# A change to a kernel

A Trainium2 kernel in raw Bass for eight cores. Each change is traced through the code before it is run; then its result is given, and at the end why.

## The reference

~~~python
import numpy as np
import jax
import jax.numpy as jnp
def _softmax(x, axis=-1):
    return jax.nn.softmax(x, axis=axis)
def _gelu(x):
    return jax.nn.gelu(x, approximate=True)
def _silu(x):
    return jax.nn.silu(x)
def _sigmoid(x):
    return jax.nn.sigmoid(x)
def _layernorm(x, axis=-1, eps=1e-5):
    m = jnp.mean(x, axis=axis, keepdims=True)
    v = jnp.var(x, axis=axis, keepdims=True)
    return (x - m) / jnp.sqrt(v + eps)
def _scatter_add(tgt, idx, src, axis=0):
    return tgt.at[idx].add(src)
def _segment_sum(src, seg, n):
    return jax.ops.segment_sum(src, seg, n)
kernel_name = 'mk_seq_preln_d1_jaxref_1024_ed0070'
def setup_inputs(seed: int = 0):
    np.random.seed(seed)
    _w = jnp.asarray
    def _L0_attn_setup():
        import jax, jax.numpy as jnp
        import numpy as np
        NUM_HEADS = 16
        USE_MASKING = True
        NEG_INF = -1000000000.0
        key = jax.random.key(seed)
        k1, k2 = jax.random.split(key)
        B, S, D = (2, 2048, 1024)
        x = jax.random.normal(k1, (B, S, D), dtype=jnp.float32)
        qkv_weights = jax.random.normal(k2, (D, 3 * D), dtype=jnp.float32) * (1.0 / np.sqrt(D))
        return {'x': x, 'qkv_weights': qkv_weights}
    _L0_attn_in = _L0_attn_setup()
    def _L0_ffn_setup():
        import jax, jax.numpy as jnp
        import numpy as np
        B, S, H = (2, 1024, 1024)
        DFF = 2048
        E = 8
        TOPK = 2
        def _expert_ffn(x, w1, b1, w2, b2, wg, bg, w3, b3):
            x1 = jnp.einsum('bsh,hf->bsf', x, w1) + b1
            x2 = jnp.einsum('bsh,hf->bsf', x, w2) + b2
            z = x1 * x2
            s = jax.nn.silu(jnp.einsum('bsf,fg->bsg', z, wg) + bg)
            return jnp.einsum('bsg,gh->bsh', s, w3) + b3
        key = jax.random.key(seed)
        ks = jax.random.split(key, 12)
        sc = 0.02
        return {'x': jax.random.normal(ks[0], (B, S, H), jnp.float32), 'gate_w': jax.random.normal(ks[1], (H, E), jnp.float32) * sc, 'gate_b': jnp.zeros((E,), jnp.float32), 'w1': jax.random.normal(ks[2], (E, H, DFF), jnp.float32) * sc, 'b1': jnp.zeros((E, DFF), jnp.float32), 'w2': jax.random.normal(ks[3], (E, H, DFF), jnp.float32) * sc, 'b2': jnp.zeros((E, DFF), jnp.float32), 'wg': jax.random.normal(ks[4], (E, DFF, DFF), jnp.float32) * sc, 'bg': jnp.zeros((E, DFF), jnp.float32), 'w3': jax.random.normal(ks[5], (E, DFF, H), jnp.float32) * sc, 'b3': jnp.zeros((E, H), jnp.float32)}
    _L0_ffn_in = _L0_ffn_setup()
    _d = {
        "L0_attn_x": _L0_attn_in["x"],
        "L0_attn_qkv_weights": _L0_attn_in["qkv_weights"],
        "L0_ffn_gate_w": _L0_ffn_in["gate_w"],
        "L0_ffn_gate_b": _L0_ffn_in["gate_b"],
        "L0_ffn_w1": _L0_ffn_in["w1"],
        "L0_ffn_b1": _L0_ffn_in["b1"],
        "L0_ffn_w2": _L0_ffn_in["w2"],
        "L0_ffn_b2": _L0_ffn_in["b2"],
        "L0_ffn_wg": _L0_ffn_in["wg"],
        "L0_ffn_bg": _L0_ffn_in["bg"],
        "L0_ffn_w3": _L0_ffn_in["w3"],
        "L0_ffn_b3": _L0_ffn_in["b3"],
    }
    _x0 = _d["L0_attn_x"]
    _d["L0_attn_x"] = jax.random.normal(jax.random.fold_in(jax.random.key(seed), 1), (4, 4096, 1024), dtype=_x0.dtype)
    del _x0
    return _d
def reference(L0_attn_x, L0_attn_qkv_weights, L0_ffn_gate_w, L0_ffn_gate_b, L0_ffn_w1, L0_ffn_b1, L0_ffn_w2, L0_ffn_b2, L0_ffn_wg, L0_ffn_bg, L0_ffn_w3, L0_ffn_b3):
    def _L0_attn_ref(x, qkv_weights):
        import jax, jax.numpy as jnp
        import numpy as np
        NUM_HEADS = 16
        USE_MASKING = True
        NEG_INF = -1000000000.0
        B, S, D = x.shape
        H = NUM_HEADS
        Dh = D // H
        qkv = jnp.einsum('bsd,de->bse', x, qkv_weights)
        qkv = qkv.reshape(-1, 3 * D)
        pre_q = qkv[:, 0 * D:1 * D].reshape(-1, S, H, Dh)
        pre_k = qkv[:, 1 * D:2 * D].reshape(-1, S, H, Dh)
        pre_v = qkv[:, 2 * D:3 * D].reshape(-1, S, H, Dh)
        q = jnp.transpose(pre_q, (0, 2, 1, 3)).reshape(-1, S, Dh)
        v = jnp.transpose(pre_v, (0, 2, 1, 3)).reshape(-1, S, Dh)
        k = jnp.transpose(pre_k, (0, 2, 3, 1)).reshape(-1, S, Dh)
        scale = jnp.asarray(np.sqrt(Dh), dtype=x.dtype)
        a = jnp.einsum('aib,ajb->aij', q, k) / scale
        if USE_MASKING:
            tril = jnp.tril(jnp.ones((S, S), dtype=x.dtype))[None]
            a = tril * a + NEG_INF * (1.0 - tril)
        a = jax.nn.softmax(a, axis=-1)
        heads = jnp.einsum('aij,ajb->aib', a, v)
        heads = heads.reshape(-1, H, S, Dh)
        heads = jnp.transpose(heads, (0, 2, 1, 3)).reshape(-1, S, D)
        return heads
    def _L0_ffn_ref(x, gate_w, gate_b, w1, b1, w2, b2, wg, bg, w3, b3):
        import jax, jax.numpy as jnp
        import numpy as np
        B, S, H = (2, 1024, 1024)
        DFF = 2048
        E = 8
        TOPK = 2
        def _expert_ffn(x, w1, b1, w2, b2, wg, bg, w3, b3):
            x1 = jnp.einsum('bsh,hf->bsf', x, w1) + b1
            x2 = jnp.einsum('bsh,hf->bsf', x, w2) + b2
            z = x1 * x2
            s = jax.nn.silu(jnp.einsum('bsf,fg->bsg', z, wg) + bg)
            return jnp.einsum('bsg,gh->bsh', s, w3) + b3
        logits = jnp.einsum('bsh,he->bse', x, gate_w) + gate_b
        topv, topi = jax.lax.top_k(logits, TOPK)
        probs = jax.nn.softmax(topv, axis=-1)
        out = jnp.zeros_like(x)
        for e in range(E):
            we = jnp.sum(probs * (topi == e), axis=-1)
            y = _expert_ffn(x, w1[e], b1[e], w2[e], b2[e], wg[e], bg[e], w3[e], b3[e])
            out = out + we[..., None] * y
        return out
    x = L0_attn_x
    x = x + _L0_attn_ref(_layernorm(x, axis=-1), L0_attn_qkv_weights)
    x = x + _L0_ffn_ref(_layernorm(x, axis=-1), L0_ffn_gate_w, L0_ffn_gate_b, L0_ffn_w1, L0_ffn_b1, L0_ffn_w2, L0_ffn_b2, L0_ffn_wg, L0_ffn_bg, L0_ffn_w3, L0_ffn_b3)
    return x
~~~

## The kernel

This version passes the check below. Parts that the changes do not touch are left out, as marked.

~~~python
import numpy as np
import ml_dtypes
import collections
from contextlib import ExitStack
import concourse.bass as bass
import concourse.mybir as mybir
from concourse.bass_utils import run_bass_kernel_spmd
F32 = mybir.dt.float32
BF16 = mybir.dt.bfloat16
I32 = mybir.dt.int32
AF = mybir.ActivationFunctionType
ALU = mybir.AluOpType
AX = mybir.AxisListType
B, S, D = 4, 4096, 1024
NH, DH = 16, 64
E, DFF = 8, 2048
NT = 16
NT_SEQ = 32
HC = 8
FC = DFF // 128
GC = DFF // 128
NEG = -1.0e9
NHP = NH // 2
NPB = 6
PLAG = 3
def attention_order():
    ev = []
    def put(time, kind, hp, a, h=0, b=0):
        ev.append((time, len(ev), kind, hp, a, h, b))
# ... lines 30 to 64 left out
    for _, _, kind, hp, a, h, b in ev:
        slot = before = None
# ... lines 67 to 74 left out
ORDER = attention_order()
TAKEN = {"K": "a_k", "Q": "a_q", "V": "v_v", "M": "v_m", "T": "v_t", "S": "a_p", "X": "v_x"}
TB = 256
NTT = TB // 128
CAP = 2048 // TB
NBLK = 4096 // TB + E - 1
NDYN = NBLK - E
NFIRST = 33
NCH = 20
CHUNK = 4096
CST = {}
_o = 0
for _n, _w in (("iota8", 8), ("kT", CAP), ("tri", 64), ("ib", NDYN), ("b1", E), ("icp", NCH), ("pcol", 1), ("slot", NBLK * NTT)):
    CST[_n] = (_o, _o + _w)
    _o += _w
NCST = _o
DX = D + 8
SEMS = (
# ... lines 93 to 100 left out
def build_program():
    nc = bass.Bass("TRN2", target_bir_lowering=False)
    din = {}
    din["x_seq"] = nc.dram_tensor("x_seq", [NT_SEQ, 128, D], F32, kind="ExternalInput").ap()
    din["wq"] = nc.dram_tensor("wq", [NHP * 128, D], F32, kind="ExternalInput").ap()
    din["wk"] = nc.dram_tensor("wk", [NHP // 2 * 128, 2 * D], F32, kind="ExternalInput").ap()
    din["wv"] = nc.dram_tensor("wv", [NHP // 2 * 128, 2 * D], F32, kind="ExternalInput").ap()
    din["gate_w"] = nc.dram_tensor("gate_w", [D, E], F32, kind="ExternalInput").ap()
    din["gate_b"] = nc.dram_tensor("gate_b", [1, E], F32, kind="ExternalInput").ap()
    din["wtab"] = nc.dram_tensor("wtab", [E * NCH * 128, CHUNK], F32, kind="ExternalInput").ap()
    din["btab"] = nc.dram_tensor("btab", [E * 128, 48], F32, kind="ExternalInput").ap()
    din["b3"] = nc.dram_tensor("b3", [E, D], F32, kind="ExternalInput").ap()
    din["cst"] = nc.dram_tensor("cst", [128, NCST], F32, kind="ExternalInput").ap()
    din["cbf"] = nc.dram_tensor("cbf", [128, 7 * 128], BF16, kind="ExternalInput").ap()
    din["ident_f"] = nc.dram_tensor("ident_f", [128, 128], F32, kind="ExternalInput").ap()
    out_hbm = nc.dram_tensor("out", [(NT + 1) * 128, D], F32, kind="ExternalOutput").ap()
    scr = {}
    scr["wq"] = nc.dram_tensor("scr_wq", [NHP * 128, D], BF16, kind="Internal").ap()
    scr["wk"] = nc.dram_tensor("scr_wk", [NHP // 2 * 128, 2 * D], BF16, kind="Internal").ap()
    scr["wv"] = nc.dram_tensor("scr_wv", [NHP // 2 * 128, 2 * D], BF16, kind="Internal").ap()
    scr["att"] = nc.dram_tensor("scr_att", [NT, 128, D], F32, kind="Internal").ap()
    scr["w"] = nc.dram_tensor("scr_w", [(E - 1) * NCH * 128, CHUNK], BF16, kind="Internal").ap()
    scr["b3"] = nc.dram_tensor("scr_b3", [E, D], BF16, kind="Internal").ap()
    scr["xd"] = nc.dram_tensor("scr_xd", [NBLK * TB, DX // 2], F32, kind="Internal").ap()
    with ExitStack() as ctx:
        sb = lambda n, s_, dt: ctx.enter_context(nc.sbuf_tensor(n, s_, dt))
        sm = {n: ctx.enter_context(nc.semaphore(n)) for n in SEMS}
        xst_sem = [ctx.enter_context(nc.semaphore(f"q_xst{j}")) for j in range(8)]
        wq_sem, wk_sem, wv_sem = (ctx.enter_context(nc.semaphore(f"q_w{j}")) for j in "qkv")
        qs_sem = [ctx.enter_context(nc.semaphore(f"q_qs{j}")) for j in range(2)]
        att_sem = [ctx.enter_context(nc.semaphore(f"q_att{j}")) for j in range(4)]
        xo_sem = [ctx.enter_context(nc.semaphore(f"q_xo{j}")) for j in range(NT // 4)]
        w_sem = [ctx.enter_context(nc.semaphore(f"g_w{c}")) for c in range(NCH)]
        ws_sem = [ctx.enter_context(nc.semaphore(f"q_ws{c}")) for c in range(NCH)]
        bs_sem = [ctx.enter_context(nc.semaphore(f"q_bs{j}")) for j in range(2)]
        b_sem = [ctx.enter_context(nc.semaphore(f"g_b{j}")) for j in range(2)]
        b3_sem = [ctx.enter_context(nc.semaphore(f"g_b3{j}")) for j in range(2)]
        y_sem = [ctx.enter_context(nc.semaphore(f"g_y{j}")) for j in range(NTT)]
# ... lines 139 to 153 left out
        asb = lambda n, s_, dt: actx.enter_context(nc.sbuf_tensor(n, s_, dt))
        aps = lambda n, s_, dt: actx.enter_context(nc.psum_tensor(n, s_, dt))
# ... lines 156 to 163 left out
        with ExitStack() as lctx:
            lsb = lambda n, s_, dt: lctx.enter_context(nc.sbuf_tensor(n, s_, dt))
# ... lines 166 to 170 left out
            psTR = [lctx.enter_context(nc.psum_tensor(f"psTR{j}", [128, 1024], BF16)) for j in range(4)]
        kT = [asb(f"kT{j}", [128, S], BF16) for j in range(4)]
# ... lines 173 to 176 left out
        att = [asb(f"att{j}", [128, 512], F32) for j in range(4)]
# ... lines 178 to 184 left out
        with ExitStack() as l2ctx:
            l2sb = lambda n, s_, dt: l2ctx.enter_context(nc.sbuf_tensor(n, s_, dt))
            l2ps = lambda n, s_, dt: l2ctx.enter_context(nc.psum_tensor(n, s_, dt))
# ... lines 188 to 191 left out
            x2 = l2sb("x2", [128, NT * D], F32)
            atl = [l2sb(f"atl{j}", [128, D], F32) for j in range(NT)]
# ... lines 194 to 202 left out
            pos = l2sb("pos", [128, NT * E], F32)
            top = l2sb("top", [128, 4 * NT], F32)
            cmpk = l2sb("cmpk", [128, 64], F32)
            cmpb = l2sb("cmpb", [128, NDYN * E], F32)
            e8 = l2sb("e8", [128, 4 * E], F32)
            eb = l2sb("eb", [128, 2 * NDYN], F32)
            far = l2sb("far", [128, NT * E], F32)
            psT2 = [l2ps(f"psT2{j}", [128, 1024], BF16) for j in range(2)]
            psG = [l2ps(f"psG{j}", [128, 512], F32) for j in range(2)]
            psR = l2ps("psR", [128, 512], F32)
            psN = l2ps("psN", [128, 512], F32)
        fsb = lambda n, s_, dt: ctx.enter_context(nc.sbuf_tensor(n, s_, dt))
# ... lines 215 to 224 left out
        bias = [fsb(f"bias{j}", [128, 48], F32) for j in range(2)]
        b3r = [fsb(f"b3r{j}", [2, D], BF16) for j in range(2)]
        with ExitStack() as wctx:
            wbuf = [wctx.enter_context(nc.sbuf_tensor(f"wbuf{c}", [128, CHUNK], BF16)) for c in range(NCH)]
        psA1 = [ctx.enter_context(nc.psum_tensor(f"psA1{j}", [128, 512], F32)) for j in range(2)]
        psA2 = [ctx.enter_context(nc.psum_tensor(f"psA2{j}", [128, 512], F32)) for j in range(2)]
        psB = [ctx.enter_context(nc.psum_tensor(f"psB{j}", [128, 512], F32)) for j in range(2)]
        psC = [ctx.enter_context(nc.psum_tensor(f"psC{j}", [128, 512], F32)) for j in range(2)]
        def cc(name):
            return cst[:, CST[name][0]:CST[name][1]]
        def te(buf):
            return buf[:, :].rearrange("p (t e) -> p t e", e=E)
        def per_tile(ap):
            return ap.rearrange("p (t o) -> p t o", o=1).broadcast_to([128, NT, E])
        def per_expert(ap, n):
            return ap.rearrange("p (o e) -> p o e", o=1).broadcast_to([128, n, E])
        def sync_program(q):
# ... lines 242 to 248 left out
            def load_q(hp):
                q.dma_start(out=wq_sl[:, :], in_=scr["wq"][hp * 128:(hp + 1) * 128, :]).then_inc(wq_sem, 16)
            def load_k(p2):
                q.dma_start(out=wk_sl[:, :], in_=scr["wk"][p2 * 128:(p2 + 1) * 128, :]).then_inc(wk_sem, 16)
            def load_v(p2):
                q.dma_start(out=wv_sl[:, :], in_=scr["wv"][p2 * 128:(p2 + 1) * 128, :]).then_inc(wv_sem, 16)
            def swap_q(hp):
                q.wait_ge(sm["a_q"], 4 * (hp + 1))
                buf = qT[hp % 2]
                for k in range(2):
                    q.dma_start(out=buf[64 * k:64 * k + 64, 2048:4096],
                                in_=buf[64 - 64 * k:128 - 64 * k, 0:2048]).then_inc(qs_sem[hp % 2], 16)
            def store_att(hp):
                for g in range(4):
                    n = hp * 4 + g
                    q.wait_ge(sm["v_x"], 2 * n + 2)
                    q.dma_start(out=scr["att"][4 * g:4 * g + 4, :, hp * 128:(hp + 1) * 128].rearrange("a p d -> p a d"),
                                in_=att[n % 4][:, :].rearrange("p (a d) -> p a d", a=4)).then_inc(att_sem[n % 4], 16)
# ... lines 267 to 286 left out
            for i in range(NT):
                q.dma_start(out=x2[:, i * D:(i + 1) * D], in_=din["x_seq"][2 * i]).then_inc(xo_sem[i // 4], 16)
                q.dma_start(out=atl[i][:, :], in_=scr["att"][i]).then_inc(xo_sem[i // 4], 16)
            for i in range(NT):
                q.wait_ge(sm["v_add"], i + 1)
                q.dma_start(out=out_hbm[i * 128:(i + 1) * 128, :], in_=x2[:, i * D:(i + 1) * D]).then_inc(sm["q_x2d"], 16)
            q.dma_start(out=out_hbm[NT * 128:, :], in_=x2[:, 0:D]).then_inc(sm["q_x2d"], 16)
            q.wait_ge(sm["g_xd"], 32 * 16)
            q.wait_ge(sm["q_x2d"], 16 * (NT + 1))
            def load_biases(e):
                q.dma_start(out=bias[e % 2][:, :], in_=din["btab"][e * 128:(e + 1) * 128, :]).then_inc(bs_sem[e % 2], 16)
                q.dma_start(out=b3r[e % 2][0:1, :], in_=scr["b3"][e:e + 1, :]).then_inc(bs_sem[e % 2], 16)
            def load_piece(e, c):
                q.wait_ge(sm["g_cast"], 16 * (5 * e + c // 4 + 2))
                r = (e * NCH + c) * 128
                q.dma_start(out=wbuf[c][:, :], in_=scr["w"][r:r + 128, :]).then_inc(ws_sem[c], 16)
            load_biases(0)
            for c in range(NCH):
                load_piece(0, c)
            for b in range(E - 1):
                if b + 1 < E:
                    if b:
                        q.wait_ge(sm["a_s"], GC * b)
                        q.wait_ge(sm["v_z"], FC * b)
                        q.wait_ge(sm["p_c"], 2 * NTT * b)
                    load_biases(b + 1)
                if b + 1 < E - 1:
                    for c in range(16):
                        if c < 8:
                            q.wait_ge(sm["p_a"], FC * b + 4 * (c // 2) + 4)
                        else:
                            q.wait_ge(sm["p_b"], GC * b + 2 * (c - 8) + 2)
                        load_piece(b + 1, c)
                if b + 1 < E - 1:
                    for hh in range(2):
                        for c in (16 + 2 * hh, 17 + 2 * hh):
                            q.wait_ge(sm["p_c"], 2 * NTT * b + NTT * (hh + 1))
                            load_piece(b + 1, c)
        def gpsimd_program(g):
            for buf, nm, sem in ((wk_sl, "wk", sm["g_wk0"]), (wq_sl, "wq", sm["g_wq0"]), (wv_sl, "wv", sm["g_wv0"])):
                g.dma_start(out=buf[:, :], in_=din[nm][0:128, :]).then_inc(sem, 16)
            g.dma_start(out=gb_sb[:, :], in_=din["gate_b"]).then_inc(sm["g_gate"], 16)
            g.dma_start(out=gw_sb[:, :].rearrange("p (c e) -> p c e", c=HC),
# ... lines 330 to 342 left out
            def cast(n):
                g.wait_ge(sm["g_cast"], 16 * (n + 1))
                g.dma_start(out=scr["w"][n * rows:(n + 1) * rows, :],
                            in_=din["wtab"][n * rows:(n + 1) * rows, :]).then_inc(sm["g_cast"], 16)
            def piece_free(b, c):
                if c < 8:
                    g.wait_ge(sm["p_a"], FC * (b - 1) + 4 * (c // 2) + 4)
                elif c < 16:
                    g.wait_ge(sm["p_b"], GC * (b - 1) + 2 * (c - 8) + 2)
                else:
                    g.wait_ge(sm["p_c"], 2 * NTT * (b - 1) + NTT * ((c - 16) // 2 + 1))
# ... lines 354 to 359 left out
            for i in range(NT):
                for dst in (dst1, dst2):
                    g.indirect_dma_start(out=scr["xd"], out_offset=bass.IndirectOffsetOnAxis(ap=dst[:, i:i + 1], axis=0),
                                         in_=xn2[:, i * DX // 2:(i + 1) * DX // 2], in_offset=None).then_inc(sm["g_xd"], 16)
            last_row = g.to_reg((E - 1) * NCH * 128 - 1)
            def add_rows(b):
                for tt in range(NTT):
                    if tt:
                        g.wait_ge(y_sem[tt - 1], 16 * (b + 1))
                    elif b:
                        g.wait_ge(y_sem[NTT - 1], 16 * b)
                    g.wait_ge(sm["v_y"], b * 2 * NTT + NTT + tt + 1)
                    g.indirect_dma_start(out=out_hbm,
                                         out_offset=bass.IndirectOffsetOnAxis(ap=trow[b % 2][:, tt:tt + 1], axis=0),
                                         in_=y_sb[:, tt * D:(tt + 1) * D], in_offset=None,
                                         compute_op=ALU.add).then_inc(y_sem[tt], 16)
            for b in range(E - 2):
                add_rows(b)
                if NFIRST + b < (E - 1) * NCH // 4:
                    cast(NFIRST + b)
            for c in range(NCH):
                piece_free(E - 1, c)
                r = ((E - 1) * NCH + c) * 128
                g.dma_start(out=wbuf[c][:, :], in_=din["wtab"][r:r + 128, :]).then_inc(w_sem[c], 16)
            add_rows(E - 2)
            g.wait_ge(sm["g_cast"], 16 * ((E - 1) * NCH // 4 + 1))
            for b in range(E, NBLK):
                j, d = b % 2, b - E
                g.wait_ge(sm["a_s"], GC * (b - 1))
                g.wait_ge(sm["v_z"], FC * (b - 1))
                g.wait_ge(sm["p_c"], 2 * NTT * (b - 1))
                g.indirect_dma_start(out=bias[j][:, :], out_offset=None, in_=din["btab"],
                                     in_offset=bass.IndirectOffsetOnAxis(ap=idxb[:, d:d + 1], axis=0)
                                     ).then_inc(b_sem[j], 16)
                g.indirect_dma_start(out=b3r[j][:, :], out_offset=None, in_=scr["b3"],
                                     in_offset=bass.IndirectOffsetOnAxis(ap=idx3[0:2, d:d + 1], axis=0)
                                     ).then_inc(b3_sem[j], 16)
                for c in range(NCH):
                    piece_free(b, c)
                    g.indirect_dma_start(out=wbuf[c][:, :], out_offset=None, in_=scr["w"],
                                         in_offset=bass.IndirectOffsetOnAxis(
                                             ap=idxw[:, d * NCH + c:d * NCH + c + 1], axis=0),
                                         bounds_check=last_row, oob_is_err=False
                                         ).then_inc(w_sem[c], 16)
                add_rows(b - 1)
            add_rows(NBLK - 1)
            for j in range(NTT):
                g.wait_ge(y_sem[j], 16 * NBLK)
        def tensor_program(t):
            t.wait_ge(sm["q_const"], 48)
# ... lines 410 to 545 left out
            def rows_back(b, tt):
                if tt == 0:
                    t.wait_ge(sm["q_xr"], 16 * (b + 1))
                if b >= 2:
                    t.wait_ge(sm["v_y"], (b - 1) * 2 * NTT)
                for hc in range(HC):
                    ins = t.transpose(psC[tt % 2][:, :].bitcast(BF16)[:, hc * 128:(hc + 1) * 128],
                                      xrowb[:, tt * DX + hc * 128: tt * DX + (hc + 1) * 128], ident_bf)
                ins.then_inc(sm["p_xt"], 1)
# ... lines 555 to 557 left out
            for b in range(NBLK):
                x = xT[b % 2]
                t.wait_ge(sm["v_xT2"], NTT * (b + 1))
                for f in range(FC):
                    j, m = f % 2, b * FC + f
                    if f % 4 == 0:
                        for c in (f // 2, f // 2 + 1):
                            t.wait_ge(ws_sem[c] if b < E - 1 else w_sem[c], 16 * (b + 1 if b < E - 1 else b + 2 - E))
                    if m >= 2:
                        t.wait_ge(sm["v_z"], m - 1)
                    for ps, wb in ((psA2, wbuf[f // 4 * 2 + 1]), (psA1, wbuf[f // 4 * 2])):
                        for hc in range(HC):
# ... lines 570 to 573 left out
                for gc in range(GC):
                    j, m = gc % 2, b * GC + gc
                    if gc % 2 == 0:
                        c = 8 + gc // 2
                        t.wait_ge(ws_sem[c] if b < E - 1 else w_sem[c], 16 * (b + 1 if b < E - 1 else b + 2 - E))
                    if m >= 2:
                        t.wait_ge(sm["a_s"], m - 1)
                    for f in range(FC):
                        if gc == 0:
# ... lines 583 to 591 left out
                if b < E:
                    t.wait_ge(bs_sem[b % 2], 32 * (b // 2 + 1))
                else:
                    t.wait_ge(b3_sem[b % 2], 16 * ((b - E) // 2 + 1))
                for m in range(2 * NTT):
# ... lines 597 to 602 left out
                    for gc in range(GC):
                        if gc % 8 == 0:
                            c = 16 + hh * 2 + gc // 8
                            t.wait_ge(ws_sem[c] if b < E - 1 else w_sem[c], 16 * (b + 1 if b < E - 1 else b + 2 - E))
                        if m == 0:
                            t.wait_ge(sm["a_s"], b * GC + gc + 1)
                        ins = t.matmul(psC[m % 2][:, :], s_sb[:, gc * TB + tt * 128:gc * TB + (tt + 1) * 128],
                                       wbuf[16 + hh * 2 + gc // 8][:, (gc % 8) * 512:(gc % 8 + 1) * 512],
                                       start=False, stop=(gc == GC - 1))
                    ins.then_inc(sm["p_c"], 1)
        def vector_program(v):
            own = [0]
            def step(ins):
                ins.then_inc(sm["v_self"], 1)
                own[0] += 1
            def settle():
                v.wait_ge(sm["v_self"], own[0])
            v.wait_ge(sm["q_const"], 48)
            v.tensor_scalar(zero_sb[:, D // 2:D // 2 + 1], cc("pcol"), float(NT * 128), None,
                            ALU.add).then_inc(sm["v_tok"], 1)
# ... lines 623 to 635 left out
            def scales(n4):
                v.wait_ge(sm["a_sd"], n4 + 1)
                step(v.reciprocal(sd1[n4 % 2][:, 4:8], sd1[n4 % 2][:, 0:4]))
                settle()
                v.scalar_tensor_tensor(sd1[n4 % 2][:, 8:12],
                                       mv[n4 % 2][:, :].rearrange("p (k o) -> p k o", o=2)[:, :, 0], -1.0,
                                       sd1[n4 % 2][:, 4:8], ALU.mult, ALU.mult).then_inc(sm["v_nb"], 1)
# ... lines 643 to 656 left out
            for kind, hp, a, h, b, slot, before in ORDER:
# ... lines 658 to 698 left out
                elif kind == "X":
# ... lines 700 to 707 left out
                    v.tensor_tensor(att[n4 % 4][:, :].rearrange("p (t h f) -> p t h f", h=2, f=64)[:, :, h, :],
                                    p3[:, :, h * 64:h * 64 + 64],
                                    r4.rearrange("p (t o) -> p t o", o=1).broadcast_to([128, 4, 64]),
                                    ALU.mult).then_inc(sm["v_x"], 1)
            def residual(i4):
                v.wait_ge(xo_sem[i4], 8 * 16)
                for i in range(4 * i4, 4 * i4 + 4):
                    v.scalar_tensor_tensor(x2[:, i * D:(i + 1) * D], x2[:, i * D:(i + 1) * D], 1.0, atl[i][:, :],
                                           ALU.mult, ALU.add, accum_out=sm1[:, i:i + 1]).then_inc(sm["v_add"], 1)
            def col(k, i4):
                return st2[:, k * NT + 4 * i4:k * NT + 4 * i4 + 4]
            settle()
# ... lines 720 to 750 left out
                step(v.scalar_tensor_tensor(te(cnd), te(oh), -8.0, per_expert(cc("iota8"), NT),
                                            ALU.mult, ALU.add))
# ... lines 753 to 761 left out
            step(v.tensor_tensor(tw[:, 0:NT], m1, m2, ALU.subtract))
            v.tensor_tensor(tw[:, NT:2 * NT], m2, m1, ALU.subtract).then_inc(sm["v_top"], 1)
            v.wait_ge(sm["p_rank"], 1)
            cnt, more, cend, base = (e8[:, k * E:(k + 1) * E] for k in range(4))
            rank = psR[:, 0:NT * E].rearrange("p (t e) -> p t e", e=E)
            step(v.tensor_copy(cnt, psN[:, 0:E]))
            step(v.tensor_scalar(te(far), rank, float(TB), None, ALU.is_ge))
            step(v.tensor_tensor(te(pos), rank, per_expert(cc("b1"), NT), ALU.add))
# ... lines 770 to 775 left out
            step(v.tensor_reduce(more, cmpk[:, 0:E * CAP].rearrange("p (e k) -> p e k", k=CAP), AX.X, ALU.add))
            settle()
            step(v.tensor_tensor(cmpk[:, 0:64].rearrange("p (e k) -> p e k", k=E), per_expert(more, E),
# ... lines 779 to 782 left out
            step(v.tensor_tensor(base, cend, more, ALU.subtract))
# ... lines 784 to 787 left out
            step(v.tensor_scalar(base, base, float(TB), float((E - 1) * TB), ALU.mult, ALU.add))
            step(v.tensor_reduce(eb[:, 0:NDYN], te(cmpb), AX.X, ALU.add))
            settle()
            step(v.tensor_tensor(base, base, cc("b1"), ALU.subtract))
            step(v.tensor_scalar(eb[:, 0:NDYN], eb[:, 0:NDYN], -1.0, float(E - 1), ALU.mult, ALU.add))
            settle()
            step(v.tensor_scalar(eb[:, 0:NDYN], eb[:, 0:NDYN], 0.0, None, ALU.max))
            settle()
            step(v.tensor_tensor(te(far), te(far), per_expert(base, NT), ALU.mult))
            settle()
            step(v.tensor_tensor(pos[:, :], pos[:, :], far[:, :], ALU.add))
# ... lines 799 to 801 left out
            step(v.tensor_scalar(idxb[:, :], eb[:, 0:NDYN], 128.0, cc("pcol"), ALU.mult, ALU.add))
# ... lines 803 to 805 left out
            step(v.tensor_scalar(cmpb[:, 0:1], eb[:, 0:1], float(E - 1), None, ALU.is_equal))
# ... lines 807 to 822 left out
            step(v.tensor_copy(ext[:, :, D // 2], cc("icp")[:, 0:NT]))
# ... lines 824 to 828 left out
            def rows_kept(b, tt):
                v.wait_ge(sm["p_xt"], b * NTT + tt + 1)
                v.tensor_copy(xT[b % 2][:, :].rearrange("p (c q2) -> p c q2", c=HC)[:, :, tt * 128:(tt + 1) * 128],
                              psC[tt % 2][:, :].bitcast(BF16).rearrange("p (c q2) -> p c q2", c=HC)
                              ).then_inc(sm["v_xT2"], 1)
# ... lines 834 to 852 left out
            for b in range(NBLK):
                if b < E:
                    v.wait_ge(bs_sem[b % 2], 32 * (b // 2 + 1))
                else:
                    v.wait_ge(b_sem[b % 2], 16 * ((b - E) // 2 + 1))
# ... lines 858 to 876 left out
        def scalar_program(a):
            def roots(n4, buf):
                a.wait_ge(sm["v_var"], n4 + 1)
                a.activation(buf, buf, AF.Sqrt).then_inc(sm["a_sd"], 1)
# ... lines 881 to 930 left out
            def squares(i4):
                for i in range(4 * i4, 4 * i4 + 4):
                    a.wait_ge(sm["v_add"], i + 1)
                    if i:
                        a.wait_ge(sm["a_sq"], i)
                    a.activation(junk2[:, :], x2[:, i * D:(i + 1) * D], AF.Square,
                                 accum_out=sq1[:, i:i + 1]).then_inc(sm["a_sq"], 1)
# ... lines 938 to 949 left out
            def load_rows(b):
                a.dma_start(out=xrow[:, :].rearrange("p (t d) -> p t d", t=NTT),
                            in_=scr["xd"][b * TB:(b + 1) * TB, :].rearrange("(t p) d -> p t d", p=128)
                            ).then_inc(sm["q_xr"], 16)
# ... lines 954 to 957 left out
            for b in range(NBLK):
                bs = bias[b % 2]
                if b < E:
                    a.wait_ge(bs_sem[b % 2], 32 * (b // 2 + 1))
                else:
                    a.wait_ge(b_sem[b % 2], 16 * ((b - E) // 2 + 1))
# ... lines 964 to 988 left out
_CACHE = {}
def _get_program():
    if "nc" not in _CACHE:
        _CACHE["nc"] = build_program()
    return _CACHE["nc"]
def kernel(**inputs):
# ... lines 995 to 1006 left out
    wtab = np.empty((E, NCH, 128, CHUNK), np.float32)
    for n, nm in ((0, "w1"), (1, "w2")):
# ... lines 1009 to 1011 left out
    btab = np.empty((E, 128, 48), np.float32)
    for n, nm in ((0, "b1"), (1, "b2"), (2, "bg")):
        btab[:, :, n * 16:(n + 1) * 16] = arr(nm).reshape(E, 16, 128).transpose(0, 2, 1)
    cst = np.empty((128, NCST), np.float32)
    for nm, val in (("iota8", np.arange(E)), ("kT", TB * (1 + np.arange(CAP))), ("tri", np.triu(np.ones((E, E))).reshape(-1)),
                    ("ib", np.arange(NDYN)), ("b1", TB * np.arange(E)), ("icp", None), ("pcol", np.arange(128)[:, None]),
# ... lines 1018 to 1062 left out
~~~

## The check

Each version is built for the chip and then run in the instruction-level simulator with its race detector on. The run must end, and the outputs must be finite and agree with the reference within bounds. A version can fail by a data race, a semaphore race, a deadlock, NaN or inf, wrong values, a read of memory that it has not written, or a refusal by the build. The simulator fills memory that was never written with NaN and refuses most reads of bytes that still belong to an earlier tile. The race detector takes semaphore waits and drains, with what follows from them, as order. Queue order serves between TensorE's matmuls and transposes, except in the row-tile case below; on another engine it does not order a compute instruction's write after an earlier compute instruction's read, whatever the distance. It also counts as data races, when nothing orders them, two engines on one PSUM bank and 32-partition quadrant, reads included; two matmuls from different row tiles of one tiling mode into one bank and quadrant; and two Pool instructions in which different Q7 cores both read or both write the same 16 partitions, the cores being counted from each operand's start partition. A wait on an engine's compute instruction covers its earlier compute instructions. Most reads of SBUF or PSUM bytes last written under another tensor's name are refused, padding included.

## Change 1, to the kernel above

~~~diff
--- before.py
+++ after.py
@@ -78,13 +78,15 @@
 NTT = TB // 128
 CAP = 2048 // TB
 NBLK = 4096 // TB + E - 1
-NDYN = NBLK - E
-NFIRST = 33
+NDYN = NBLK - 1
+NFIRST = 35
 NCH = 20
 CHUNK = 4096
+NPRE = 8
+NAL = 6
 CST = {}
 _o = 0
-for _n, _w in (("iota8", 8), ("kT", CAP), ("tri", 64), ("ib", NDYN), ("b1", E), ("icp", NCH), ("pcol", 1), ("slot", NBLK * NTT)):
+for _n, _w in (("iota8", 8), ("kT", CAP), ("tri", 64), ("ib", NDYN), ("icp", NCH), ("pcol", 1), ("slot", NBLK * NTT)):
     CST[_n] = (_o, _o + _w)
     _o += _w
 NCST = _o
@@ -119,7 +121,7 @@
     scr["wk"] = nc.dram_tensor("scr_wk", [NHP // 2 * 128, 2 * D], BF16, kind="Internal").ap()
     scr["wv"] = nc.dram_tensor("scr_wv", [NHP // 2 * 128, 2 * D], BF16, kind="Internal").ap()
     scr["att"] = nc.dram_tensor("scr_att", [NT, 128, D], F32, kind="Internal").ap()
-    scr["w"] = nc.dram_tensor("scr_w", [(E - 1) * NCH * 128, CHUNK], BF16, kind="Internal").ap()
+    scr["w"] = nc.dram_tensor("scr_w", [E * NCH * 128, CHUNK], BF16, kind="Internal").ap()
     scr["b3"] = nc.dram_tensor("scr_b3", [E, D], BF16, kind="Internal").ap()
     scr["xd"] = nc.dram_tensor("scr_xd", [NBLK * TB, DX // 2], F32, kind="Internal").ap()
     with ExitStack() as ctx:
@@ -130,9 +132,10 @@
         qs_sem = [ctx.enter_context(nc.semaphore(f"q_qs{j}")) for j in range(2)]
         att_sem = [ctx.enter_context(nc.semaphore(f"q_att{j}")) for j in range(4)]
         xo_sem = [ctx.enter_context(nc.semaphore(f"q_xo{j}")) for j in range(NT // 4)]
+        xl_sem = [ctx.enter_context(nc.semaphore(f"q_xl{j}")) for j in range(NAL)]
         w_sem = [ctx.enter_context(nc.semaphore(f"g_w{c}")) for c in range(NCH)]
         ws_sem = [ctx.enter_context(nc.semaphore(f"q_ws{c}")) for c in range(NCH)]
-        bs_sem = [ctx.enter_context(nc.semaphore(f"q_bs{j}")) for j in range(2)]
+        bs_sem = ctx.enter_context(nc.semaphore("q_bs"))
         b_sem = [ctx.enter_context(nc.semaphore(f"g_b{j}")) for j in range(2)]
         b3_sem = [ctx.enter_context(nc.semaphore(f"g_b3{j}")) for j in range(2)]
         y_sem = [ctx.enter_context(nc.semaphore(f"g_y{j}")) for j in range(NTT)]
@@ -182,6 +185,7 @@
         ring = [aps(f"ring{j}", [128, 1024], F32) for j in range(3)]
         acc = aps("acc", [128, 1024], F32)
         actx.close()
+        wbuf = [ctx.enter_context(nc.sbuf_tensor(f"wbuf{c}", [128, CHUNK], BF16)) for c in range(NPRE)]
         with ExitStack() as l2ctx:
             l2sb = lambda n, s_, dt: l2ctx.enter_context(nc.sbuf_tensor(n, s_, dt))
             l2ps = lambda n, s_, dt: l2ctx.enter_context(nc.psum_tensor(n, s_, dt))
@@ -190,7 +194,7 @@
             xn2b = xn2[:, :].bitcast(BF16)
             xn2T = [l2sb(f"xn2T{j}", [128, HC * 128], BF16) for j in range(2)]
             x2 = l2sb("x2", [128, NT * D], F32)
-            atl = [l2sb(f"atl{j}", [128, D], F32) for j in range(NT)]
+            atl = [l2sb(f"atl{j}", [128, D], F32) for j in range(NAL)]
             sm1 = l2sb("sm1", [128, NT], F32)
             sq1 = l2sb("sq1", [128, NT], F32)
             st2 = l2sb("st2", [128, 5 * NT], F32)
@@ -206,7 +210,6 @@
             cmpb = l2sb("cmpb", [128, NDYN * E], F32)
             e8 = l2sb("e8", [128, 4 * E], F32)
             eb = l2sb("eb", [128, 2 * NDYN], F32)
-            far = l2sb("far", [128, NT * E], F32)
             psT2 = [l2ps(f"psT2{j}", [128, 1024], BF16) for j in range(2)]
             psG = [l2ps(f"psG{j}", [128, 512], F32) for j in range(2)]
             psR = l2ps("psR", [128, 512], F32)
@@ -224,8 +227,7 @@
         y_sb = fsb("y_sb", [128, NTT * D], F32)
         bias = [fsb(f"bias{j}", [128, 48], F32) for j in range(2)]
         b3r = [fsb(f"b3r{j}", [2, D], BF16) for j in range(2)]
-        with ExitStack() as wctx:
-            wbuf = [wctx.enter_context(nc.sbuf_tensor(f"wbuf{c}", [128, CHUNK], BF16)) for c in range(NCH)]
+        wbuf += [fsb(f"wbuf{c}", [128, CHUNK], BF16) for c in range(NPRE, NCH)]
         psA1 = [ctx.enter_context(nc.psum_tensor(f"psA1{j}", [128, 512], F32)) for j in range(2)]
         psA2 = [ctx.enter_context(nc.psum_tensor(f"psA2{j}", [128, 512], F32)) for j in range(2)]
         psB = [ctx.enter_context(nc.psum_tensor(f"psB{j}", [128, 512], F32)) for j in range(2)]
@@ -286,42 +288,24 @@
                 q.wait_ge(att_sem[j], 16 * NHP)
             for i in range(NT):
                 q.dma_start(out=x2[:, i * D:(i + 1) * D], in_=din["x_seq"][2 * i]).then_inc(xo_sem[i // 4], 16)
-                q.dma_start(out=atl[i][:, :], in_=scr["att"][i]).then_inc(xo_sem[i // 4], 16)
+                if i >= NAL:
+                    q.wait_ge(sm["v_add"], i - NAL + 1)
+                q.dma_start(out=atl[i % NAL][:, :], in_=scr["att"][i]).then_inc(xl_sem[i % NAL], 16)
+            def load_piece(c):
+                q.wait_ge(sm["g_cast"], 16 * (c // 4 + 2))
+                q.dma_start(out=wbuf[c][:, :], in_=scr["w"][c * 128:(c + 1) * 128, :]).then_inc(ws_sem[c], 16)
+            for c in range(NPRE):
+                load_piece(c)
             for i in range(NT):
                 q.wait_ge(sm["v_add"], i + 1)
                 q.dma_start(out=out_hbm[i * 128:(i + 1) * 128, :], in_=x2[:, i * D:(i + 1) * D]).then_inc(sm["q_x2d"], 16)
             q.dma_start(out=out_hbm[NT * 128:, :], in_=x2[:, 0:D]).then_inc(sm["q_x2d"], 16)
             q.wait_ge(sm["g_xd"], 32 * 16)
             q.wait_ge(sm["q_x2d"], 16 * (NT + 1))
-            def load_biases(e):
-                q.dma_start(out=bias[e % 2][:, :], in_=din["btab"][e * 128:(e + 1) * 128, :]).then_inc(bs_sem[e % 2], 16)
-                q.dma_start(out=b3r[e % 2][0:1, :], in_=scr["b3"][e:e + 1, :]).then_inc(bs_sem[e % 2], 16)
-            def load_piece(e, c):
-                q.wait_ge(sm["g_cast"], 16 * (5 * e + c // 4 + 2))
-                r = (e * NCH + c) * 128
-                q.dma_start(out=wbuf[c][:, :], in_=scr["w"][r:r + 128, :]).then_inc(ws_sem[c], 16)
-            load_biases(0)
-            for c in range(NCH):
-                load_piece(0, c)
-            for b in range(E - 1):
-                if b + 1 < E:
-                    if b:
-                        q.wait_ge(sm["a_s"], GC * b)
-                        q.wait_ge(sm["v_z"], FC * b)
-                        q.wait_ge(sm["p_c"], 2 * NTT * b)
-                    load_biases(b + 1)
-                if b + 1 < E - 1:
-                    for c in range(16):
-                        if c < 8:
-                            q.wait_ge(sm["p_a"], FC * b + 4 * (c // 2) + 4)
-                        else:
-                            q.wait_ge(sm["p_b"], GC * b + 2 * (c - 8) + 2)
-                        load_piece(b + 1, c)
-                if b + 1 < E - 1:
-                    for hh in range(2):
-                        for c in (16 + 2 * hh, 17 + 2 * hh):
-                            q.wait_ge(sm["p_c"], 2 * NTT * b + NTT * (hh + 1))
-                            load_piece(b + 1, c)
+            q.dma_start(out=bias[0][:, :], in_=din["btab"][0:128, :]).then_inc(bs_sem, 16)
+            q.dma_start(out=b3r[0][0:1, :], in_=scr["b3"][0:1, :]).then_inc(bs_sem, 16)
+            for c in range(NPRE, NCH):
+                load_piece(c)
         def gpsimd_program(g):
             for buf, nm, sem in ((wk_sl, "wk", sm["g_wk0"]), (wq_sl, "wq", sm["g_wq0"]), (wv_sl, "wv", sm["g_wv0"])):
                 g.dma_start(out=buf[:, :], in_=din[nm][0:128, :]).then_inc(sem, 16)
@@ -361,7 +345,7 @@
                 for dst in (dst1, dst2):
                     g.indirect_dma_start(out=scr["xd"], out_offset=bass.IndirectOffsetOnAxis(ap=dst[:, i:i + 1], axis=0),
                                          in_=xn2[:, i * DX // 2:(i + 1) * DX // 2], in_offset=None).then_inc(sm["g_xd"], 16)
-            last_row = g.to_reg((E - 1) * NCH * 128 - 1)
+            last_row = [g.to_reg(n * NCH * 128 - 1) for n in (E - 1, E)]
             def add_rows(b):
                 for tt in range(NTT):
                     if tt:
@@ -373,18 +357,10 @@
                                          out_offset=bass.IndirectOffsetOnAxis(ap=trow[b % 2][:, tt:tt + 1], axis=0),
                                          in_=y_sb[:, tt * D:(tt + 1) * D], in_offset=None,
                                          compute_op=ALU.add).then_inc(y_sem[tt], 16)
-            for b in range(E - 2):
-                add_rows(b)
-                if NFIRST + b < (E - 1) * NCH // 4:
-                    cast(NFIRST + b)
-            for c in range(NCH):
-                piece_free(E - 1, c)
-                r = ((E - 1) * NCH + c) * 128
-                g.dma_start(out=wbuf[c][:, :], in_=din["wtab"][r:r + 128, :]).then_inc(w_sem[c], 16)
-            add_rows(E - 2)
-            g.wait_ge(sm["g_cast"], 16 * ((E - 1) * NCH // 4 + 1))
-            for b in range(E, NBLK):
-                j, d = b % 2, b - E
+            g.wait_ge(sm["g_xd"], 32 * 16)
+            g.wait_ge(sm["q_x2d"], 16 * (NT + 1))
+            for b in range(1, NBLK):
+                j, d = b % 2, b - 1
                 g.wait_ge(sm["a_s"], GC * (b - 1))
                 g.wait_ge(sm["v_z"], FC * (b - 1))
                 g.wait_ge(sm["p_c"], 2 * NTT * (b - 1))
@@ -394,14 +370,18 @@
                 g.indirect_dma_start(out=b3r[j][:, :], out_offset=None, in_=scr["b3"],
                                      in_offset=bass.IndirectOffsetOnAxis(ap=idx3[0:2, d:d + 1], axis=0)
                                      ).then_inc(b3_sem[j], 16)
+                g.wait_ge(sm["g_cast"], 16 * (5 * min(b, E - 1) + 6))
                 for c in range(NCH):
                     piece_free(b, c)
-                    g.indirect_dma_start(out=wbuf[c][:, :], out_offset=None, in_=scr["w"],
+                    g.indirect_dma_start(out=wbuf[c][:, :], out_offset=None,
+                                         in_=scr["w"][0:(E if b >= E - 1 else E - 1) * NCH * 128, :],
                                          in_offset=bass.IndirectOffsetOnAxis(
                                              ap=idxw[:, d * NCH + c:d * NCH + c + 1], axis=0),
-                                         bounds_check=last_row, oob_is_err=False
+                                         bounds_check=last_row[b >= E - 1], oob_is_err=False
                                          ).then_inc(w_sem[c], 16)
                 add_rows(b - 1)
+                if NFIRST + b - 1 < E * NCH // 4:
+                    cast(NFIRST + b - 1)
             add_rows(NBLK - 1)
             for j in range(NTT):
                 g.wait_ge(y_sem[j], 16 * NBLK)
@@ -562,7 +542,7 @@
                     j, m = f % 2, b * FC + f
                     if f % 4 == 0:
                         for c in (f // 2, f // 2 + 1):
-                            t.wait_ge(ws_sem[c] if b < E - 1 else w_sem[c], 16 * (b + 1 if b < E - 1 else b + 2 - E))
+                            t.wait_ge(w_sem[c] if b else ws_sem[c], 16 * max(1, b))
                     if m >= 2:
                         t.wait_ge(sm["v_z"], m - 1)
                     for ps, wb in ((psA2, wbuf[f // 4 * 2 + 1]), (psA1, wbuf[f // 4 * 2])):
@@ -575,7 +555,7 @@
                     j, m = gc % 2, b * GC + gc
                     if gc % 2 == 0:
                         c = 8 + gc // 2
-                        t.wait_ge(ws_sem[c] if b < E - 1 else w_sem[c], 16 * (b + 1 if b < E - 1 else b + 2 - E))
+                        t.wait_ge(w_sem[c] if b else ws_sem[c], 16 * max(1, b))
                     if m >= 2:
                         t.wait_ge(sm["a_s"], m - 1)
                     for f in range(FC):
@@ -589,10 +569,10 @@
                         rows_back(b + 1, (gc - 6) // 3)
                 if b + 1 < NBLK:
                     t.wait_ge(sm["v_xT2"], NTT * (b + 2))
-                if b < E:
-                    t.wait_ge(bs_sem[b % 2], 32 * (b // 2 + 1))
+                if b == 0:
+                    t.wait_ge(bs_sem, 32)
                 else:
-                    t.wait_ge(b3_sem[b % 2], 16 * ((b - E) // 2 + 1))
+                    t.wait_ge(b3_sem[b % 2], 16 * ((b + 1) // 2))
                 for m in range(2 * NTT):
                     hh, tt = m // NTT, m % NTT
                     n = b * 2 * NTT + m
@@ -603,7 +583,7 @@
                     for gc in range(GC):
                         if gc % 8 == 0:
                             c = 16 + hh * 2 + gc // 8
-                            t.wait_ge(ws_sem[c] if b < E - 1 else w_sem[c], 16 * (b + 1 if b < E - 1 else b + 2 - E))
+                            t.wait_ge(w_sem[c] if b else ws_sem[c], 16 * max(1, b))
                         if m == 0:
                             t.wait_ge(sm["a_s"], b * GC + gc + 1)
                         ins = t.matmul(psC[m % 2][:, :], s_sb[:, gc * TB + tt * 128:gc * TB + (tt + 1) * 128],
@@ -710,9 +690,10 @@
                                     r4.rearrange("p (t o) -> p t o", o=1).broadcast_to([128, 4, 64]),
                                     ALU.mult).then_inc(sm["v_x"], 1)
             def residual(i4):
-                v.wait_ge(xo_sem[i4], 8 * 16)
+                v.wait_ge(xo_sem[i4], 4 * 16)
                 for i in range(4 * i4, 4 * i4 + 4):
-                    v.scalar_tensor_tensor(x2[:, i * D:(i + 1) * D], x2[:, i * D:(i + 1) * D], 1.0, atl[i][:, :],
+                    v.wait_ge(xl_sem[i % NAL], 16 * (i // NAL + 1))
+                    v.scalar_tensor_tensor(x2[:, i * D:(i + 1) * D], x2[:, i * D:(i + 1) * D], 1.0, atl[i % NAL][:, :],
                                            ALU.mult, ALU.add, accum_out=sm1[:, i:i + 1]).then_inc(sm["v_add"], 1)
             def col(k, i4):
                 return st2[:, k * NT + 4 * i4:k * NT + 4 * i4 + 4]
@@ -762,40 +743,32 @@
             step(v.tensor_tensor(tw[:, 0:NT], m1, m2, ALU.subtract))
             v.tensor_tensor(tw[:, NT:2 * NT], m2, m1, ALU.subtract).then_inc(sm["v_top"], 1)
             v.wait_ge(sm["p_rank"], 1)
-            cnt, more, cend, base = (e8[:, k * E:(k + 1) * E] for k in range(4))
-            rank = psR[:, 0:NT * E].rearrange("p (t e) -> p t e", e=E)
+            cnt, nblk, cend, base = (e8[:, k * E:(k + 1) * E] for k in range(4))
             step(v.tensor_copy(cnt, psN[:, 0:E]))
-            step(v.tensor_scalar(te(far), rank, float(TB), None, ALU.is_ge))
-            step(v.tensor_tensor(te(pos), rank, per_expert(cc("b1"), NT), ALU.add))
             settle()
             step(v.tensor_tensor(cmpk[:, 0:E * CAP].rearrange("p (e k) -> p e k", k=CAP),
                                  cnt.rearrange("p (e o) -> p e o", o=1).broadcast_to([128, E, CAP]),
                                  cc("kT").rearrange("p (o k) -> p o k", o=1).broadcast_to([128, E, CAP]),
                                  ALU.is_gt))
             settle()
-            step(v.tensor_reduce(more, cmpk[:, 0:E * CAP].rearrange("p (e k) -> p e k", k=CAP), AX.X, ALU.add))
-            settle()
-            step(v.tensor_tensor(cmpk[:, 0:64].rearrange("p (e k) -> p e k", k=E), per_expert(more, E),
+            step(v.tensor_reduce(nblk, cmpk[:, 0:E * CAP].rearrange("p (e k) -> p e k", k=CAP), AX.X, ALU.add))
+            settle()
+            step(v.tensor_tensor(cmpk[:, 0:64].rearrange("p (e k) -> p e k", k=E), per_expert(nblk, E),
                                  cc("tri").rearrange("p (e k) -> p e k", k=E), ALU.mult))
             settle()
             step(v.tensor_reduce(cend, cmpk[:, 0:64].rearrange("p (e k) -> p e k", k=E), AX.X, ALU.add))
             settle()
-            step(v.tensor_tensor(base, cend, more, ALU.subtract))
+            step(v.tensor_tensor(base, cend, nblk, ALU.subtract))
             step(v.tensor_tensor(te(cmpb),
                                  cc("ib").rearrange("p (b o) -> p b o", o=1).broadcast_to([128, NDYN, E]),
                                  per_expert(cend, NDYN), ALU.is_ge))
             settle()
-            step(v.tensor_scalar(base, base, float(TB), float((E - 1) * TB), ALU.mult, ALU.add))
+            step(v.tensor_scalar(base, base, float(TB), None, ALU.mult))
             step(v.tensor_reduce(eb[:, 0:NDYN], te(cmpb), AX.X, ALU.add))
             settle()
-            step(v.tensor_tensor(base, base, cc("b1"), ALU.subtract))
-            step(v.tensor_scalar(eb[:, 0:NDYN], eb[:, 0:NDYN], -1.0, float(E - 1), ALU.mult, ALU.add))
-            settle()
-            step(v.tensor_scalar(eb[:, 0:NDYN], eb[:, 0:NDYN], 0.0, None, ALU.max))
-            settle()
-            step(v.tensor_tensor(te(far), te(far), per_expert(base, NT), ALU.mult))
-            settle()
-            step(v.tensor_tensor(pos[:, :], pos[:, :], far[:, :], ALU.add))
+            step(v.tensor_tensor(te(pos), psR[:, 0:NT * E].rearrange("p (t e) -> p t e", e=E),
+                                 per_expert(base, NT), ALU.add))
+            step(v.tensor_scalar(eb[:, 0:NDYN], eb[:, 0:NDYN], float(E - 1), None, ALU.min))
             settle()
             step(v.tensor_tensor(cnd[:, :], pos[:, :], oh1[:, :], ALU.mult))
             step(v.tensor_tensor(lg2[:, :], pos[:, :], oh2[:, :], ALU.mult))
@@ -803,7 +776,7 @@
             step(v.tensor_copy(idx3[:, :], eb[:, 0:NDYN]))
             step(v.tensor_scalar(eb[:, NDYN:2 * NDYN], eb[:, 0:NDYN], float(NCH * 128), None, ALU.mult))
             step(v.tensor_tensor(cmpb[:, 1:NDYN], eb[:, 1:NDYN], eb[:, 0:NDYN - 1], ALU.is_equal))
-            step(v.tensor_scalar(cmpb[:, 0:1], eb[:, 0:1], float(E - 1), None, ALU.is_equal))
+            step(v.tensor_scalar(cmpb[:, 0:1], eb[:, 0:1], 0.0, None, ALU.is_equal))
             settle()
             step(v.scalar_tensor_tensor(eb[:, NDYN:2 * NDYN], cmpb[:, 0:NDYN], float(2 * E * NCH * 128),
                                         eb[:, NDYN:2 * NDYN], ALU.mult, ALU.add))
@@ -851,10 +824,10 @@
             for tt in range(NTT):
                 rows_kept(0, tt)
             for b in range(NBLK):
-                if b < E:
-                    v.wait_ge(bs_sem[b % 2], 32 * (b // 2 + 1))
+                if b == 0:
+                    v.wait_ge(bs_sem, 32)
                 else:
-                    v.wait_ge(b_sem[b % 2], 16 * ((b - E) // 2 + 1))
+                    v.wait_ge(b_sem[b % 2], 16 * ((b + 1) // 2))
                 for f in range(FC):
                     m = b * FC + f
                     v.wait_ge(sm["p_a"], m + 1)
@@ -957,10 +930,10 @@
             load_rows(0)
             for b in range(NBLK):
                 bs = bias[b % 2]
-                if b < E:
-                    a.wait_ge(bs_sem[b % 2], 32 * (b // 2 + 1))
+                if b == 0:
+                    a.wait_ge(bs_sem, 32)
                 else:
-                    a.wait_ge(b_sem[b % 2], 16 * ((b - E) // 2 + 1))
+                    a.wait_ge(b_sem[b % 2], 16 * ((b + 1) // 2))
                 for f in range(FC):
                     m = b * FC + f
                     a.wait_ge(sm["p_a2"], m + 1)
@@ -1013,8 +986,8 @@
     for n, nm in ((0, "b1"), (1, "b2"), (2, "bg")):
         btab[:, :, n * 16:(n + 1) * 16] = arr(nm).reshape(E, 16, 128).transpose(0, 2, 1)
     cst = np.empty((128, NCST), np.float32)
-    for nm, val in (("iota8", np.arange(E)), ("kT", TB * (1 + np.arange(CAP))), ("tri", np.triu(np.ones((E, E))).reshape(-1)),
-                    ("ib", np.arange(NDYN)), ("b1", TB * np.arange(E)), ("icp", None), ("pcol", np.arange(128)[:, None]),
+    for nm, val in (("iota8", np.arange(E)), ("kT", np.r_[-1.0, TB * np.arange(1, CAP)]), ("tri", np.tril(np.ones((E, E))).reshape(-1)),
+                    ("ib", 1 + np.arange(NDYN)), ("icp", None), ("pcol", np.arange(128)[:, None]),
                     ("slot", 128 * np.arange(NBLK * NTT)[None, :] + np.arange(128)[:, None])):
         if nm == "icp":
             val = 128 * np.arange(NCH)[None, :] + np.arange(128)[:, None]
~~~

### Trace

1. The diff, in order.
- Constants: NDYN 15 to 22, NFIRST 33 to 35, new NPRE=8 and NAL=6, constant `b1` dropped.
- `scr["w"]` grows to eight experts.
- `xl_sem` is added and `bs_sem` becomes one semaphore.
- `wbuf[0..7]` is allocated before the l2 buffers; `atl` becomes a ring of 6; `far` goes; `wbuf[8..19]` comes from `fsb`.
- Sync loads only block 0, with pieces 0 to 7 loaded early.
- Gpsimd gathers weights and biases for blocks 1 to 22, with sliced sources and two bounds.
- Tensor, vector and scalar waits are renumbered.
- Block numbering uses prefix sums; `kT`, `tri`, `ib` change.

2. `atl` ring. Does slot reuse race or lock? For i=6, `q.wait_ge(sm["v_add"], i - NAL + 1)` needs 1, met by residual(0), whose x2 tiles 0 to 3 and slots 0 to 3 are already issued. For i=10 it needs 5, so residual(1) must have its four x2 tiles; x2[7] was issued at i=7. For i=15 it needs 10, so residual(2) needs x2 8 to 11, issued by i=11. The reader waits `xl_sem[i % NAL]` for 16*(i//6+1): tile 0 for 16, tile 6 for 32, tile 15 (slot 3) for 48. Increments on one semaphore are separated by the `v_add` wait, so neither a lock nor an ambiguous count arises. `xo_sem` now gets four increments of 16, matching `4 * 16`.

3. Early `wbuf[0..7]`. Who used those bytes? Attention buffers, released at `actx.close()`. The sync queue first waits `att_sem[j]` for 16*NHP; each store follows `v_x`, and the last normalisation follows the PE products, hence the exponentials and projections they consume. The x2 loads rest on the same wait. Pieces wait `g_cast` at 16*(c//4+2): c=0 needs 32, c=7 needs 48, c=19 needs 96. The count starts from one earlier increment, as `cast(n)` waiting 16*(n+1) shows, so casts 0 to 4 are covered.

4. `wbuf[8..19]` and `bias[0]` over l2 memory. Sync waits `g_xd` 512 and `q_x2d` 272 first. The scatters follow the vector's index work, whose `ext` write goes into the scattered rows, and the x2 stores are complete. Gpsimd, now writing `bias[1]` early, has its own copies of both waits.

5. Space. The l2 stage has 65536 + 33024 + 4096 + 65536 + 24576 = 192768 bytes in its large tensors. The final stage's weights are unchanged at 163840 bytes, and growth there is mainly `idxw`, 7*20*4 = 560 bytes. Persistent and small tensors are partly left out, so no total can be formed.

6. Prefix logic. `kT` is -1, 256, ..., 1792, so `nblk` = max(1, ceil(cnt/256)). `tri` indexed [e,k] as lower triangular gives inclusive ends; `base` = end minus `nblk`, times 256. `ib` is 1 to 22, and counting ends not above the block number gives its expert; `min` 7 caps spare blocks. Eight experts with 4096 rows need at most 23 blocks, equal to NBLK. `pos` is rank plus base, with one PSUM input. Are dependent vector steps settled? `base` subtraction, settle, scaling, settle, then `pos`; `eb` reduction, settle, `min`, settle. Each reader has its settle.

7. Skipped loads. Index d=0 is block 1; `cmpb[:, 0:1]` compares its expert with 0, the expert in block 0, so retained weights are right. A repeat adds 40960, above either bound, so the rows stay. Since every expert has at least one block, block b's expert is at most b: blocks 1 to 6 stay within seven experts, bound 17919; blocks 7 on use 20479.

8. Cast coverage. Block b waits 16*(5*min(b,7)+6): b=1 gives 176, casts 0 to 9; b=6 gives 576, casts 0 to 34; b=7 gives 656, all 40. Casts 35 to 39 are issued after `add_rows` at b=1 to 5, so b=7 does not lock. The initial loop over NFIRST is left out.

9. Can the gather at b=1 meet an unfinished cast? Its source slice spans casts 0 to 34, and the chain of `cast` waits proves only up to 33 complete when 34 is issued; the printed b=1 wait adds nothing above 11. Cast 34 writes rows 17408 to 17919, expert 6. By step 7 the indices of block 1 reach expert 1 at most, below row 5120, so accessed bytes do not meet. On the printed `g_cast` waits alone, if a detector took the whole source slice, this would be a race. The 32 scatters into the whole of `scr["xd"]`, issued without waits between them, pass, which points to actual rows. This remains the main doubt.

10. Piece reuse. `piece_free(1,0)` needs `p_a` 4, `piece_free(1,7)` 16; `piece_free(1,15)` needs `p_b` 16; `piece_free(1,19)` needs `p_c` 4. These are block 0's last reads, and the PE had already waited `ws_sem` at 16. The PE waits `w_sem` at 16*b: 16 for b=1, 176 for b=11, 352 for b=22, matching one gather per piece and block.

11. Biases. Block 1 waits `b_sem[1]` 16, block 2 `b_sem[0]` 16, block 3 `b_sem[1]` 32, block 22 `b_sem[0]` 176. Overwriting slot b%2 waits `a_s`, `v_z` and `p_c` to the end of block b-2; for b=2 the previous load was sync's, and its readers waited `bs_sem` 32.

12. Could gpsimd lock against output adds? At iteration b it waits for all of block b-1's products before `add_rows(b-1)`. Those products need the vector to free psC into `y_sb`, which needs `add_rows(b-2)`, issued in the previous iteration. `add_rows(0)` at b=1 needs no earlier add. The order advances.

13. Forecast: no certain fault follows from the printed lines. The riskiest new access is the block 1 gather from `scr["w"]` beside cast 34, on the printed `g_cast` waits alone closed by `16 * (5 * min(b, E - 1) + 6)` together with `kT` starting at -1, provided actual rows are compared. Space is the second doubt. A pass is expected, with a data race the main alternative.

Verdict before the run: it passes the check (chance of passing: 68 in 100).

### Result

The version passed the check.

## Why change 1 passed

A near version gave wrong values:

~~~text
output 0 (4, 4096, 1024): relative error 1.653e-01 (under 2e-2 is asked for); farthest at (2, 548, 358): 0.1611778289079666 for -0.839685320854187
~~~

From that version to this one:

~~~diff
--- before.py
+++ after.py
@@ -346,5 +346,5 @@
                     g.indirect_dma_start(out=scr["xd"], out_offset=bass.IndirectOffsetOnAxis(ap=dst[:, i:i + 1], axis=0),
                                          in_=xn2[:, i * DX // 2:(i + 1) * DX // 2], in_offset=None).then_inc(sm["g_xd"], 16)
-            last_row = g.to_reg(E * NCH * 128 - 1)
+            last_row = [g.to_reg(n * NCH * 128 - 1) for n in (E - 1, E)]
             def add_rows(b):
                 for tt in range(NTT):
@@ -374,8 +374,9 @@
                 for c in range(NCH):
                     piece_free(b, c)
-                    g.indirect_dma_start(out=wbuf[c][:, :], out_offset=None, in_=scr["w"],
+                    g.indirect_dma_start(out=wbuf[c][:, :], out_offset=None,
+                                         in_=scr["w"][0:(E if b >= E - 1 else E - 1) * NCH * 128, :],
                                          in_offset=bass.IndirectOffsetOnAxis(
                                              ap=idxw[:, d * NCH + c:d * NCH + c + 1], axis=0),
-                                         bounds_check=last_row, oob_is_err=False
+                                         bounds_check=last_row[b >= E - 1], oob_is_err=False
                                          ).then_inc(w_sem[c], 16)
                 add_rows(b - 1)
@@ -986,5 +987,5 @@
         btab[:, :, n * 16:(n + 1) * 16] = arr(nm).reshape(E, 16, 128).transpose(0, 2, 1)
     cst = np.empty((128, NCST), np.float32)
-    for nm, val in (("iota8", np.arange(E)), ("kT", np.r_[-1.0, TB * np.arange(1, CAP)]), ("tri", np.triu(np.ones((E, E))).reshape(-1)),
+    for nm, val in (("iota8", np.arange(E)), ("kT", np.r_[-1.0, TB * np.arange(1, CAP)]), ("tri", np.tril(np.ones((E, E))).reshape(-1)),
                     ("ib", 1 + np.arange(NDYN)), ("icp", None), ("pcol", np.arange(128)[:, None]),
                     ("slot", 128 * np.arange(NBLK * NTT)[None, :] + np.arange(128)[:, None])):
~~~

The plan could most easily break where rows and weights must agree on an expert's block. `nblk` is multiplied by `tri` at [e,k] into `cmpk`, which is summed over k into `cend`. With `np.tril` that is a prefix sum, so `base` packs expert 0 first; counting the experts with `ib` >= `cend` into `eb` also starts at expert 0, the expert whose weights sync loads for block 0.

The near version kept `np.triu`. Then `cend` holds suffix sums: `base` puts expert 7's rows at block 0 and expert 0's last, while block 0 still carries expert 0's weights and the count still rises from 0 over later blocks. Rows meet other experts' weights, which fits finite output with relative error 1.653e-01. In the kernel before the change `triu` was right, because `eb` was flipped by `-1.0, float(E - 1)`; this change removes that flip.

The rule comes from the code; the message names no line, so the attribution rests on the arithmetic. The slice and bound alter no value here: every expert has a block, so block b's expert is at most b, and blocks 1 to 6 stay within row 17919. No run of the near version with only the `tril` edit, or with only the other edits, is shown.

On a chip. No chip run of this version is shown, and a pass in the simulator leaves that open.

The trace in hindsight. The forecast was right. Step 6 decided it: "`tri` indexed [e,k] as lower triangular gives inclusive ends", with `ib` from 1 to 22 and `base` as end minus `nblk`. Step 7 ties block 0 to expert 0.



Step 13 put the main risk at the gather beside cast 34, while the near version failed in the order of the prefix sums. The pass settles the space doubt of step 5 and shows that the check reports no race at cast 34. Steps 3, 4 and 8 lean on left-out lines: the earlier `g_cast` increment, the path into the scattered rows, and the first casts.

To carry over. When a block plan changes from suffix to prefix order, check the triangular table's orientation at [e,k] against the base offset, the block-to-expert count and the expert preloaded for block 0; all must run the same way.
